# A change to a kernel

A Trainium2 kernel in raw Bass. Each change is traced through the code before it is run; then its result is given, and at the end why.

## The inputs

From the reference program:

~~~python
kernel_name = 'mk_hybrid_d1_jaxref_r8_2201d9'
~~~

The reference program's inputs, by name, type and shape:

~~~text
L0_attn_a_x: float32 [1, 1024, 512]
L0_attn_a_in_proj_w: float32 [18560, 512]
L0_attn_a_conv_w: float32 [10240, 1, 4]
L0_attn_a_conv_b: float32 [10240]
L0_attn_a_dt_bias: float32 [128]
L0_attn_a_A_log: float32 [128]
L0_attn_a_D: float32 [128]
L0_attn_a_norm_w: float32 [8192]
L0_attn_a_out_proj_w: float32 [512, 8192]
L0_attn_b_w_attn: float32 [1536, 512]
L0_attn_b_w_proj: float32 [512, 512]
L0_attn_b_adapter_wte: float32 [10, 512]
L0_attn_b_gating: float32 [1]
L0_ffn_gate_w: float32 [16, 512]
L0_ffn_u: float32 [896, 512]
L0_ffn_g: float32 [896, 512]
L0_ffn_d: float32 [512, 896]
~~~

## The kernel

This version passes the check below. Parts that the changes do not touch are left out, as marked.

~~~python
from contextlib import ExitStack
import numpy as np
import concourse.bass as bass
from concourse import mybir
F32 = mybir.dt.float32
BF16 = mybir.dt.bfloat16
F32R = mybir.dt.float32r
ALU = mybir.AluOpType
ACT = mybir.ActivationFunctionType
AX = mybir.AxisListType.X
P = 128
T, C = 1024, 512
NT = T // P
KC = C // P
HEADS, HP, NS, G = 128, 64, 128, 8
HG = HEADS // G
# ... lines 17 to 25 left out
PARTS = 3
RK = 2 * PARTS
PR = PARTS * HG
# ... lines 29 to 33 left out
F = E * FI
FT = F // P
FH = F // 2
AH, AD = 32, 16
AT = 10
SK = 6 * AD
NEG = -1.0e30
class Signal:
    def __init__(self, ctx, nc, name):
        self.sem = ctx.enter_context(nc.semaphore(name))
# ... lines 44 to 47 left out
    def wait(self, eng, n):
        if isinstance(n, int) and n <= 0:
            return
        eng.wait_ge(self.sem, n + 1 + self.base)
def build(nc, A, out, debug=None):
# ... lines 53 to 56 left out
    qk_dram = nc.dram_tensor("qk_scratch", [2, AH, SK, T], BF16).ap()
    with ExitStack() as top:
# ... lines 59 to 64 left out
        xr = sb(top, "xr", [P, NT, C])
# ... lines 66 to 71 left out
        xn = sb(top, "xn", [P, 2, C])
        BANK = [top.enter_context(nc.psum_tensor(f"bank{i}", [P, 512], F32)) for i in range(8)]
        turned = sem(top, "turned")
        s_w, s_wd = sem(top, "d_ffn"), sem(top, "d_ffn_down")
        with ExitStack() as ahead:
            wgu = sb(ahead, "wgu", [P, KC, 2, F])
            wd = sb(ahead, "wd", [P, FT, C])
            wr = sb(ahead, "wr", [P, KC, E])
        FW = (wgu, wd, wr, s_w, s_wd)
        mixer(nc, A, FW, xr, ident, identb, nhalf, stat, mv, rstd, xn, BANK, pack_dram, rows_dram, ecum_dram, skip_dram, sb, sig, sem, turned, debug)
        sb(top, "wgu_kept", [P, KC, 2, F])
        sb(top, "wd_kept", [P, FT, C])
# ... lines 84 to 102 left out
def mixer(nc, A, FW, xr, ident, identb, nhalf, stat, mv, rstd, xn, BANK, pack_dram, rows_dram, ecum_dram, skip_dram, sb, sig, sem, turned, debug):
    with ExitStack() as ctx:
# ... lines 105 to 107 left out
        TILES = [t for c, (lo, hi) in enumerate(SHARE)
# ... lines 109 to 167 left out
        wo = sb(ctx, "wo", [P, JT, C])
# ... lines 169 to 195 left out
        s_set = sem(ctx, "m_set")
# ... lines 197 to 202 left out
        def per_head(h, c, o, n=HG, h0=0):
            return pk[:, h, c, o + h0:o + h0 + n].unsqueeze(2).broadcast_to([P, n, HP])
# ... lines 205 to 219 left out
        def pe_tile(pe, p, kind, i, bank):
            q = number(p, kind, i)
            s, tok = q % WR, slice(p[1] * HALF, (p[1] + 1) * HALF)
            dv_lo.wait(pe, q + 1)
            for k in range(KC):
                for m, (w, x) in enumerate(((wh, xh), (wh, xl), (wl, xh))):
# ... lines 226 to 228 left out
        def pe_pre(pe, g, z):
# ... lines 230 to 234 left out
            tok = slice(c * P, (c + 1) * P)
# ... lines 236 to 250 left out
        def pe_diff(pe, g, z, quarters):
# ... lines 252 to 254 left out
            for q in quarters:
                ac_mn.wait(pe, 4 * n + q - 1)
                for i in range(QH):
                    hh = slice((q * QH + i) * P, (q * QH + i + 1) * P)
# ... lines 259 to 269 left out
        def pe_slot(pe, g, z, tiles, bank, last):
            n = 8 * g + z
            h, c = z // CH, z % CH
            tok = slice(c * P, (c + 1) * P)
# ... lines 274 to 361 left out
        def tiles_of(g, z):
            h, c = z // CH, z % CH
            if isinstance(g, int) and g == G - 1 and h == 1:
# ... lines 365 to 378 left out
        def ac_high(act, q):
# ... lines 380 to 383 left out
            nc.scalar.copy(wh[:, q % WR, :, :], raws[q % RR]).then_inc(ac_hi.sem, 1)
# ... lines 385 to 421 left out
        def ac_slot(act, g, z, tiles, bank, last):
# ... lines 423 to 426 left out
            def copy(r):
                if r < len(mine):
                    TILE_BANK[(step[1], mine[r])] = bank()
                    ac_tile_copy(act, step, mine[r])
# ... lines 431 to 459 left out
            copy(0)
# ... lines 461 to 466 left out
            copy(1)
# ... lines 468 to 470 left out
            copy(2)
            tanh(1)
            copy(3)
# ... lines 474 to 476 left out
        def ac_tile_copy(act, p, i):
# ... lines 478 to 484 left out
            if h == 0:
                nc.scalar.copy(raw[:, r, 0:3], zero3[:, 0:3]).then_inc(ac_raw.sem, 1)
                nc.scalar.copy(tail[:, j, 0:3], ps[:, HALF - 3:HALF]).then_inc(ac_tail.sem, 1)
            else:
                ac_tail.wait(act, p[0] * PT + i + 1)
                nc.scalar.copy(raw[:, r, 0:3], tail[:, j, 0:3]).then_inc(ac_raw.sem, 1)
            nc.scalar.copy(raw[:, r, 3:3 + HALF], ps[:, :]).then_inc(ac_raw.sem, 1)
# ... lines 492 to 524 left out
        def dv_low(dve, q):
# ... lines 526 to 529 left out
            nc.vector.tensor_tensor(wl[:, q % WR, :, :], raws[q % RR], wh[:, q % WR, :, :], ALU.subtract).then_inc(dv_lo.sem, 1)
# ... lines 531 to 546 left out
        def dv_masked(dve, g, z, quarters):
            n = 8 * g + z
            dv_sm.wait(dve, 2 * n + 2)
            for q in quarters:
                ac_ex.wait(dve, 4 * n + q + 1)
                e3 = em[:, q, :].rearrange("p (h l) -> p h l", h=QH)
                nc.vector.tensor_tensor(e3, e3, BC[:, z % 2, 0:P].unsqueeze(1).broadcast_to([P, QH, P]),
# ... lines 554 to 561 left out
        def dv_slot(dve, g, z, tiles, bank, last):
# ... lines 563 to 601 left out
            if z < NT - 1:
                for u in range(2):
                    cols = slice(u * 512, (u + 1) * 512)
                    pe_st.wait(dve, skip_last(g, z, 2) + u + 1)
                    if z > 0:
                        po_s1.wait(dve, skip_both(g, z) + 1)
                        nc.vector.tensor_tensor(st[:, cols], st[:, cols], BY[u][:, :], ALU.add).then_inc(dv_st.sem, 1)
                    else:
                        pe_yo.wait(dve, skip_first(g, 0, 2))
                        nc.vector.tensor_copy(st[:, cols], BY[u][:, :]).then_inc(dv_st.sem, 1)
# ... lines 612 to 650 left out
        def po_taps(pool, g, h):
            pool.wait_ge(d_cw[h], 16 * g + 16)
            dv_cv.wait(pool, TAP * ((2 * g + h - 1) * PT) if h else TAP * (2 * g - 1) * PT)
            nc.gpsimd.tensor_tensor(cwh[:, h, :, :], cw[:, h, :, :],
                                    half1[:, :].unsqueeze(2).broadcast_to([P, PT, TAPS + 1]), ALU.mult).then_inc(po_cw.sem, 1)
# ... lines 656 to 695 left out
        with nc.Block() as block:
            @block.sync
            def _(sp):
                for i, (lo, hi) in enumerate(XCUT):
# ... lines 700 to 714 left out
                def load_decay(g, z):
                    for side in range(2):
                        sp.dma_start(EC[64 * side:64 * side + 64, :].rearrange("p (j t) -> p j t", j=JT),
                                     ecum_dram[bass.ds(g * HG, HG), z * P:(z + 1) * P].rearrange("(j s) t -> s j t", s=2)
                                     [side:side + 1].broadcast_to([64, JT, P])).then_inc(d_ec, 16)
# ... lines 720 to 751 left out
                sp.wait_ge(s_set, 3)
# ... lines 753 to 759 left out
                def slot_loads(g, z, end):
# ... lines 761 to 766 left out
                    if end and z == NT - 2:
                        wgu, wd, wr, s_w, s_wd = FW
                        pe_P.wait(sp, LAST_TILE)
                        sp.dma_start(wr[:, :, :], A["gate_w"]).then_inc(s_w, 16)
                        sp.dma_start(wgu[:, :, :, :], A["w_gu"]).then_inc(s_w, 16)
# ... lines 772 to 796 left out
            def _(pool):
# ... lines 798 to 808 left out
                for z in range(NT):
                    cols = slice(z * P, (z + 1) * P)
                    pool.wait_ge(ln_xt, 2 * (z + 1))
                    nc.gpsimd.tensor_tensor(xl[:, :, cols], xnT[:, :, cols], xh[:, :, cols], ALU.subtract).then_inc(p_ch, 1)
                def prologue(bank):
                    nc.gpsimd.memset(zero3[:, :], 0.0).then_inc(s_set, 1)
                    nc.gpsimd.memset(RW[:, :, :], 0.0).then_inc(s_set, 1)
                    pool.wait_ge(s_set, 2)
                    nc.gpsimd.memset(RW[0:RK, :, :], 1.0).then_inc(s_set, 1)
                    nc.gpsimd.memset(half1[:, :], 0.5).then_inc(s_set, 1)
                    nc.gpsimd.memset(ones1[:, :], 1.0).then_inc(s_set, 1)
                    pool.wait_ge(s_set, 5)
# ... lines 821 to 824 left out
            def _(pe):
# ... lines 826 to 857 left out
                def prologue(bank):
                    pe.wait_ge(ln_xt, 2 * NT)
                    pe.wait_ge(p_ch, 2 * NT)
                    for q, (kind, i) in enumerate(TILES):
# ... lines 862 to 878 left out
            def _(act):
# ... lines 880 to 884 left out
                for i, n in enumerate(("dt_bias", "A_log", "D")):
                    act.dma_start(rows[:, i, :], A[n].rearrange("(a n) -> a n", a=1).broadcast_to([P, HEADS])).then_inc(s_c, 16)
                for z in range(NT):
                    act.wait_ge(ln_ps, z + 1)
                    for dst in (xnT, xh):
                        nc.scalar.copy(dst[:, :, z * P:(z + 1) * P],
# ... lines 891 to 904 left out
                def prologue(bank):
# ... lines 906 to 913 left out
                    for q, (kind, i) in enumerate(TILES):
                        if q == 2:
                            decays()
                            act.wait_ge(s_set, 5)
# ... lines 918 to 935 left out
            def _(dve):
# ... lines 937 to 947 left out
                for z in range(NT):
# ... lines 949 to 954 left out
                    nc.vector.tensor_scalar(xn[:, z % 2, :], xr[:, z, :], mv[:, z % 2, 0:1],
                                            rstd[:, z % 2:z % 2 + 1], ALU.subtract, ALU.mult).then_inc(ln_xn, 1)
                def softplus_argument():
                    dve.wait_ge(s_c, 16 * 7)
                    dve.wait_ge(dt_ps, 1)
                    bias = rows[:, 0, :].unsqueeze(1).broadcast_to([P, CH, HEADS])
# ... lines 961 to 973 left out
                def step_decay():
# ... lines 975 to 980 left out
                    chain(nc.vector.scalar_tensor_tensor(
                        rem[:, :].rearrange("p (z h) -> p z h", z=NT), dt[:, :].rearrange("p (z h) -> p z h", z=NT),
                        -1.0, rows[:, 1, :].unsqueeze(1).broadcast_to([P, NT, HEADS]), ALU.mult, ALU.mult))
                def decay_parts():
# ... lines 985 to 989 left out
                    for i in range(2):
                        nc.vector.tensor_copy(v3[:, i * 512:(i + 1) * 512], BANK[6 + i][:, :])
                        o = nc.vector.tensor_tensor(v1[:, i * 512:(i + 1) * 512], BANK[6 + i][:, :],
                                                    cum[:, i * 512:(i + 1) * 512], ALU.subtract)
# ... lines 994 to 998 left out
                    for i in range(PARTS):
                        chain(nc.vector.tensor_copy(part[:, 0, i, :], src[:, :]))
                        if i < PARTS - 1:
                            chain(nc.vector.tensor_tensor(rem[:, :], src[:, :], part[:, 0, i, :], ALU.subtract))
# ... lines 1003 to 1007 left out
                    for side in range(2):
                        half = slice(64 * side, 64 * side + 64)
# ... lines 1010 to 1013 left out
                def prologue(bank):
# ... lines 1015 to 1021 left out
                    for q, (kind, i) in enumerate(TILES):
                        if q == 2:
                            decay_parts()
                            dve.wait_ge(s_set, 5)
# ... lines 1026 to 1042 left out
def norm_transpose(eng, kind, S, xr, ident, nhalf, stat, mv, rstd, xn, xnT, banks):
# ... lines 1044 to 1052 left out
    for z in range(NT):
        r = z % 2
        if kind == "vector":
# ... lines 1056 to 1060 left out
            eng.tensor_scalar(xn[:, r, :], xr[:, z, :], mv[:, r, 0:1], rstd[:, r:r + 1],
                              ALU.subtract, ALU.mult).then_inc(S["xn"], 1)
# ... lines 1063 to 1072 left out
        elif kind == "scalar":
            eng.wait_ge(S["ps"], z + 1)
            eng.copy(xnT[:, :, z * P:(z + 1) * P],
                     banks[r][:, :].rearrange("p (k t) -> p k t", k=KC)).then_inc(S["xt"], 1)
def ffn(nc, A, FW, SG, xr, ident, nhalf, stat, mv, rstd, xn, BANK, sb, sig, sem, tag, out=None):
    wgu, wd, wr, s_w, s_wd = FW
    with ExitStack() as ctx:
# ... lines 1080 to 1087 left out
        gh = b("wgu_hi", [P, KC, 2, F], F32R)
        gl = b("wgu_lo", [P, KC, 2, F], F32R)
        dh = b("wd_hi", [P, FT, C], F32R)
        dl = b("wd_lo", [P, FT, C], F32R)
        DCUT = [slice(2 * i, min(2 * i + 2, FT)) for i in range(4)]
# ... lines 1093 to 1114 left out
        (v_st, p_rs, v_xn, t_x, a_x, t_r, t_g, t_u, v_m, a_e, v_r, a_th, v_sg, v_u, p_h, t_h, a_h, t_o, v_o,
         p_xl, v_hl, a_w, v_wl, p_wl) = (
# ... lines 1117 to 1141 left out
        with nc.Block() as block:
            @block.tensor
            def _(pe):
                def front(z, r):
                    if not isinstance(z, int) or z >= 2:
                        turn_h(z - 2, r)
                    elif z == 1:
                        p_wl.wait(pe, 4)
                    v_xn.wait(pe, z + 1)
                    v_m.wait(pe, z)
                    a_e.wait(pe, z)
                    for k in range(KC):
                        mm = nc.tensor.transpose(BX[:, k * P:(k + 1) * P], xn[:, r, k * P:(k + 1) * P], ident[:, :])
                    mm.then_inc(t_x.sem, 1)
                def mid(z, r):
                    if isinstance(z, int) and z == 0:
                        pe.wait_ge(s_w, 32)
                    a_x.wait(pe, 2 * z + 2)
                    for k in range(KC):
# ... lines 1161 to 1170 stand in the diff
                                    mm = nc.tensor.matmul(banks[u][:, 0:FH], left[:, r, k, :],
                                                          right[:, k, which, u * FH:(u + 1) * FH],
                                                          start=(k == 0 and i == 0), stop=(k == KC - 1 and i == 2))
                            mm.then_inc(s.sem, 1)
                def turn_h(z, r):
                    p_h.wait(pe, z + 1)
                    for u in range(2):
                        v_hl.wait(pe, 2 * z + u - 1)
                        for j in range(4 * u, min(4 * u + 4, FT)):
                            mm = nc.tensor.transpose(BH[u][:, (j % 4) * P:(j % 4 + 1) * P],
                                                     hh[:, r, j * P:(j + 1) * P], ident[:, :])
                        mm.then_inc(t_h.sem, 1)
                def back(z, r):
                    if isinstance(z, int) and z >= NT - 2:
                        turn_h(z, r)
                    v_o.wait(pe, z)
                    for j in range(FT):
                        if j % 4 == 0:
                            a_h.wait(pe, 2 * z + j // 4 + 1)
                        for i, right in enumerate((dh, dl)):
# ... lines 1191 to 1198 left out
            def _(act):
                def front(z, r):
                    if not isinstance(z, int) or z >= 2:
# ... lines 1202 to 1204 left out
                    for dst in (xT, xh):
                        nc.scalar.copy(dst[:, r, :, :], BX[:, :].rearrange("p (k t) -> p k t", k=KC)).then_inc(a_x.sem, 1)
                def mid(z, r):
                    v_m.wait(act, z + 1)
                    v_r.wait(act, NR * z)
                    nc.scalar.activation(pr[:, :], BX[:, 0:E], ACT.Exp, bias=nm[:, :], accum_out=sm[:, 0:1])\
                        .then_inc(a_e.sem, 1)
                    p_h.wait(act, z - 1)
                    for u in range(2):
                        t_g.wait(act, 2 * z + u + 1)
                        nc.scalar.activation(th[:, r, u * FH:(u + 1) * FH], BG[u][:, 0:FH], ACT.Tanh, scale=0.5)\
                            .then_inc(a_th.sem, 1)
                def back(z, r):
                    if isinstance(z, int) and z >= NT - 2:
                        take_h(z, r)
                def take_h(z, r):
                    t_o.wait(act, z)
                    for u in range(2):
                        t_h.wait(act, 2 * z + u + 1)
                        n = min(4, FT - 4 * u)
                        nc.scalar.copy(hTh[:, 4 * u:4 * u + n, :],
# ... lines 1226 to 1233 stand in the diff
                        act.wait_ge(s_wd, 16)
                        for cut in DCUT:
                            nc.scalar.copy(dh[:, cut, :], wd[:, cut, :]).then_inc(a_w.sem, 1)
                steps(act, first_front, mid, back, (a_x, a_e, a_th, a_h))
            @block.gpsimd
            def _(pool):
                nc.gpsimd.iota(rev[:, :], [[-1, E]], base=E, channel_multiplier=0,
                               allow_small_or_imprecise_dtypes=True).then_inc(s_rev, 1)
                def front(z, r):
                    v_st.wait(pool, 3 * z + 3)
                    nc.gpsimd.tensor_tensor(rstd[:, r:r + 1], rstd[:, r:r + 1], nhalf[:, :], ALU.pow).then_inc(p_rs.sem, 1)
                def mid(z, r):
                    pass
                def back(z, r):
                    v_u.wait(pool, 2 * z + 2)
                    v_r.wait(pool, NR * z + NR)
                    t_h.wait(pool, 2 * (z - 1))
                    nc.gpsimd.tensor_tensor(hh[:, r, :].rearrange("p (e i) -> p e i", e=E),
                                            th[:, r, :].rearrange("p (e i) -> p e i", e=E),
                                            wt[:, r, :].unsqueeze(2).broadcast_to([P, E, FI]), ALU.mult).then_inc(p_h.sem, 1)
                def lo(z, r):
                    a_x.wait(pool, 2 * z + 2)
                    nc.gpsimd.tensor_tensor(xl[:, r, :, :], xT[:, r, :, :], xh[:, r, :, :], ALU.subtract).then_inc(p_xl.sem, 1)
# ... lines 1257 to 1260 left out
                for i, cut in enumerate(DCUT):
                    a_w.wait(pool, KC + i + 1)
                    nc.gpsimd.tensor_tensor(dl[:, cut, :], wd[:, cut, :], dh[:, cut, :], ALU.subtract).then_inc(p_wl.sem, 1)
# ... lines 1264 to 1275 left out
            def _(dve):
                def front(z, r):
# ... lines 1278 to 1285 left out
                    nc.vector.tensor_scalar(xn[:, r, :], tile(z), mv[:, r, 0:1], rstd[:, r:r + 1],
                                            ALU.subtract, ALU.mult).then_inc(v_xn.sem, 1)
                def mid(z, r):
# ... lines 1289 to 1298 left out
                    if isinstance(z, int) and z == 0:
# ... lines 1300 to 1318 left out
                def late(z, r):
                    V = nc.vector
                    for u in range(2):
                        tu = th[:, r, u * FH:(u + 1) * FH]
                        a_th.wait(dve, 2 * z + u + 1)
                        V.scalar_tensor_tensor(tu, tu, 1.0, BG[u][:, 0:FH], ALU.add, ALU.mult).then_inc(v_sg.sem, 1)
                    for u in range(2):
                        tu = th[:, r, u * FH:(u + 1) * FH]
                        t_u.wait(dve, 2 * z + u + 1)
                        v_sg.wait(dve, 2 * z + u + 1)
                        V.tensor_tensor(tu, tu, BU[u][:, 0:FH], ALU.mult).then_inc(v_u.sem, 1)
                def back(z, r):
                    t_o.wait(dve, z)
                    for u in range(2):
                        n = min(4, FT - 4 * u)
                        a_h.wait(dve, 2 * z + u + 1)
                        nc.vector.tensor_tensor(hTl[:, 4 * u:4 * u + n, :], BH[u][:, 0:n * P].rearrange("p (j t) -> p j t", j=n),
                                                hTh[:, 4 * u:4 * u + n, :], ALU.subtract).then_inc(v_hl.sem, 1)
                    t_o.wait(dve, z + 1)
# ... lines 1338 to 1346 stand in the diff
            if out is not None:
                @block.sync
                def _(sp):
                    with sp.Fori(0, NT // 2) as i:
                        for r in range(2):
                            z = 2 * i + r
                            dst = out[bass.ds(z * P, P), :]
                            v_o.wait(sp, z + 1)
                            sp.dma_start(dst, tile(z)).then_inc(s_out[r], 16)
                    for r in range(2):
                        sp.wait_ge(s_out[r], 16 * (NT // 2))
def attention(nc, A, xr, ident, identb, nhalf, stat, mv, rstd, xn, BANK, qk_dram, sb, sig, sem, turned):
    PJ = [(j, P * (NT - j)) for j in range(NT)]
    OFF = [sum(n for _, n in PJ[:j]) for j in range(NT)]
    TOT = sum(n for _, n in PJ)
    with ExitStack() as ctx:
        V = sb(ctx, "at_v", [P, NT, AH, AD + 1])
        y = sb(ctx, "at_y", [P, NT, C])
        wp = sb(ctx, "at_wp", [P, KC, C])
        negm = sb(ctx, "at_negm", [P, 2, P], BF16)
        s_cst = sem(ctx, "at_dconst")
        with ExitStack() as c0:
            xnT = sb(c0, "at_xnT", [P, KC, T])
            wa = sb(c0, "at_wa", [P, KC, 3 * C])
# ... lines 1371 to 1378 left out
            adT = sb(c0, "at_adT", [P, KC, AT])
            ad8 = sb(c0, "at_ad8", [P, KC, 8, AT])
            bm1 = sb(c0, "at_bm1", [P, 8, AT])
            bm2 = sb(c0, "at_bm2", [8 * AT, P])
            akb = sb(c0, "at_akb", [P, KC, 8 * AT])
            avb = sb(c0, "at_avb", [8 * AT, KC, P])
            gat = sb(c0, "at_gat", [P, 1])
            es = sb(c0, "at_es", [P, 2, AH, AT])
            mx = sb(c0, "at_mx", [P, 2, AH])
            eT = sb(c0, "at_eT", [8 * AT, 2, 4, P])
            names = ("stat", "rstd", "xn", "ps", "xt")
            S = {n: sem(c0, "at_ln_" + n) for n in names}
            (d_w, d_c, t_q, a_q, t_p, v_ch, a_hi, a_mid, v_q, t_v, a_v, t_ak, v_ak, t_av, v_av, v_ad8,
             t_as, v_as, a_as, t_eT, a_eT, t_ya, a_ya, d_cc) = (sem(c0, "at_" + n) for n in (
                 "d_w", "d_c", "pe_q", "ac_q", "pe_perm", "dv_ch", "ac_hi", "ac_mid", "dv_part", "pe_v", "ac_v",
                 "pe_ak", "dv_ak", "pe_av", "dv_av", "dv_ad8", "pe_as", "dv_as", "ac_as", "pe_eT", "ac_eT", "pe_ya", "ac_ya", "d_cc"))
            d_pt = [sem(c0, f"at_d_part{i}") for i in range(2)]
            v_res = sem(c0, "at_dv_res")
            def split(eng, t):
# ... lines 1398 to 1402 left out
                eng.copy(part[:, r, 0, :], src).then_inc(a_hi, 1)
                eng.wait_ge(v_res, t + 1)
                eng.copy(part[:, r, 1, :], res[:, :]).then_inc(a_mid, 1)
# ... lines 1406 to 1412 left out
            with nc.Block() as block:
                @block.sync
                def _(sp):
                    sp.dma_start(wa[:, :, :], A["w_attn"]).then_inc(d_w, 16)
                    sp.dma_start(cs[:, :, :], A["cossin"]).then_inc(d_c, 16)
                    sp.dma_start(rot[:, :], A["rot"]).then_inc(d_c, 16)
                    sp.dma_start(adT[:, :, :], A["adapter"]).then_inc(d_cc, 16)
                    sp.dma_start(bm1[:, :, :], A["bm1"]).then_inc(d_cc, 16)
                    sp.dma_start(bm2[:, :], A["bm2"]).then_inc(d_cc, 16)
                    sp.dma_start(gat[:, :], A["gating"].rearrange("(a n) -> a n", a=1).broadcast_to([P, 1])).then_inc(d_cc, 16)
# ... lines 1423 to 1429 left out
                        for i, slot in WHERE[w]:
                            dst = qk_dram[w, (t % KC) * 8:(t % KC) * 8 + 8, slot * AD:(slot + 1) * AD, :]
                            sp.dma_start(dst, part[:, r, i, :]).then_inc(d_pt[r], 16)
                    for r in range(2):
                        sp.wait_ge(d_pt[r], 16 * 6 * KC)
                @block.gpsimd
                def _(pool):
                    norm_transpose(nc.gpsimd, "gpsimd", S, xr, ident, nhalf, stat, mv, rstd, xn, xnT, BANK[0:2])
                @block.tensor
                def _(pe):
                    norm_transpose(nc.tensor, "tensor", S, xr, ident, nhalf, stat, mv, rstd, xn, xnT, BANK[0:2])
                    pe.wait_ge(S["xt"], NT)
                    pe.wait_ge(d_w, 16)
                    pe.wait_ge(d_c, 32)
                    def perm(m):
                        pe.wait_ge(a_q, m + 1)
# ... lines 1446 to 1453 stand in the diff
                            mm = nc.tensor.matmul(BANK[2 + m % 2][:, :], wa[:, k, t * P:(t + 1) * P],
                                                  xnT[:, k, hf * 512:(hf + 1) * 512], start=(k == 0), stop=(k == KC - 1))
# ... lines 1456 to 1472 stand in the diff
                    def project(z):
                        if z >= 2:
                            pe.wait_ge(a_v, z - 1)
                        for k in range(KC):
                            mm = nc.tensor.matmul(BANK[6 + z % 2][:, :], xnT[:, k, z * P:(z + 1) * P], wa[:, k, 2 * C:3 * C],
                                                  start=(k == 0), stop=(k == KC - 1))
                        mm.then_inc(t_v, 1)
                    def scores(z):
                        if z >= 2:
                            pe.wait_ge(v_as, less_max(z - 2))
                        for t in range(KC):
                            mm = nc.tensor.matmul(BANK[z % 2][:, t * 8 * AT:(t + 1) * 8 * AT], qr[:, t, z * P:(z + 1) * P],
                                                  akb[:, t, :], start=True, stop=True)
                        mm.then_inc(t_as, 1)
                    def values(z):
                        pe.wait_ge(a_eT, z + 1)
                        if z >= 2:
                            pe.wait_ge(a_ya, z - 1)
                        for t in range(KC):
                            mm = nc.tensor.matmul(BANK[4 + z % 2][:, t * P:(t + 1) * P], eT[:, z % 2, t, :], avb[:, t, :],
# ... lines 1493 to 1502 stand in the diff
                        for t in range(KC):
                            mm = nc.tensor.transpose(BANK[2 + z % 2][0:8 * AT, t * P:(t + 1) * P],
                                                     es[:, z % 2, 8 * t:8 * t + 8, :].rearrange("p h a -> p (h a)"), ident[:, :])
                        mm.then_inc(t_eT, 1)
                        if z:
                            values(z - 1)
                    values(NT - 1)
                @block.scalar
                def _(act):
                    norm_transpose(nc.scalar, "scalar", S, xr, ident, nhalf, stat, mv, rstd, xn, xnT, BANK[0:2])
                    for m in range(4 * KC):
                        act.wait_ge(t_q, m + 1)
                        if m >= 2:
                            act.wait_ge(t_p, m - 1)
                            act.wait_ge(v_ch, 3 * (m - 2) + 1)
                        nc.scalar.copy(q0[:, m % 2, :], BANK[2 + m % 2][:, :]).then_inc(a_q, 1)
# ... lines 1519 to 1521 left out
                    act.wait_ge(v_ad8, 2)
                    def exps(z):
                        act.wait_ge(v_as, less_max(z))
                        nc.scalar.activation(es[:, z % 2, :, :], es[:, z % 2, :, :], ACT.Exp, scale=float(C) ** -0.5).then_inc(a_as, 1)
                    def take_y(z):
                        act.wait_ge(t_ya, z + 1)
                        nc.scalar.copy(y[:, z, :], BANK[4 + z % 2][:, :]).then_inc(a_ya, 1)
                    exps(0)
                    for z in range(NT):
                        if z + 1 < NT:
                            exps(z + 1)
                        act.wait_ge(t_v, z + 1)
                        nc.scalar.copy(V[:, z, :, 0:AD], BANK[6 + z % 2][:, :].rearrange("p (h d) -> p h d", d=AD)).then_inc(a_v, 1)
                        act.wait_ge(t_eT, z + 1)
                        if z >= 2:
                            act.wait_ge(t_ya, z - 1)
                        nc.scalar.copy(eT[:, z % 2, :, :], BANK[2 + z % 2][0:8 * AT, :].rearrange("p (t q) -> p t q", t=4)).then_inc(a_eT, 1)
                        if z:
                            take_y(z - 1)
                    take_y(NT - 1)
                @block.vector
                def _(dve):
                    norm_transpose(nc.vector, "vector", S, xr, ident, nhalf, stat, mv, rstd, xn, xnT, BANK[0:2])
                    dve.wait_ge(d_cc, 64)
# ... lines 1546 to 1553 stand in the diff
                        if t >= KC + 1 and hf == 0:
                            dve.wait_ge(a_hi, t)
                        nc.vector.tensor_tensor(dst, q0[:, m % 2, :], cs[:, 0, cols], ALU.mult).then_inc(v_ch, 1)
                        dve.wait_ge(t_p, m + 1)
                        nc.vector.tensor_tensor(t0[:, :], BANK[4 + m % 2][:, :], cs[:, 1, cols], ALU.mult).then_inc(v_ch, 1)
                        dve.wait_ge(v_ch, 3 * m + 2)
                        nc.vector.tensor_tensor(dst, dst, t0[:, :], ALU.add).then_inc(v_ch, 1)
                        dve.wait_ge(v_ch, 3 * m + 3)
                        if hf == 1:
                            r = t % 2
                            dve.wait_ge(a_hi, t + 1)
                            dve.wait_ge(a_mid, t) if t else None
                            nc.vector.tensor_tensor(res[:, :], rotated(t), part[:, r, 0, :], ALU.subtract).then_inc(v_res, 1)
                            dve.wait_ge(v_res, t + 1)
# ... lines 1568 to 1581 stand in the diff
                        dve.wait_ge(t_as, z + 1)
                        nc.vector.tensor_reduce(mx[:, z % 2, :], asc, AX, ALU.max).then_inc(v_as, 1)
                        dve.wait_ge(v_as, less_max(z) - 1)
                        if z >= 2:
                            dve.wait_ge(t_eT, z - 1)
                        nc.vector.tensor_tensor(es[:, z % 2, :, :], asc, wide(mx[:, z % 2, :]), ALU.subtract).then_inc(v_as, 1)
                    def weigh(z):
                        m, e = mx[:, z % 2, :], es[:, z % 2, :, :]
                        dve.wait_ge(a_as, z + 1)
                        dve.wait_ge(v_as, less_max(z))
                        nc.vector.tensor_reduce(m, e, AX, ALU.add).then_inc(v_as, 1)
                        dve.wait_ge(v_as, weighted(z) - 3)
                        nc.vector.reciprocal(m, m).then_inc(v_as, 1)
                        dve.wait_ge(v_as, weighted(z) - 2)
                        nc.vector.tensor_scalar(m, m, gat[:, :], None, ALU.mult).then_inc(v_as, 1)
                        dve.wait_ge(v_as, weighted(z) - 1)
                        nc.vector.tensor_tensor(e, e, wide(m), ALU.mult).then_inc(v_as, 1)
                    subtract(0)
                    for z in range(NT):
                        if z + 1 < NT:
                            subtract(z + 1)
                        weigh(z)
                    dve.wait_ge(v_as, weighted(NT - 1))
        with ExitStack() as c1:
            KM = SK + PARTS
            QS = 4
            qT = sb(c1, "at_qT", [KM, QS, T], BF16)
            kT = sb(c1, "at_kT", [KM, QS, T], BF16)
# ... lines 1610 to 1612 left out
            mz = sb(c1, "at_mz", [P, NT, KM + 1], BF16)
# ... lines 1614 to 1623 left out
            d_q = [sem(c1, f"at_d_q{r}") for r in range(2)]
            s_set = sem(c1, "at_set")
            BST, BS = BANK[0:3], BANK[3:6]
            BM, BYT = BANK[6], BANK[7]
            SC = float(AD) ** -0.5
            def pieces(lo, hi):
                return [(lo + o, min(512, hi - lo - o), o // 512) for o in range(0, hi - lo, 512)]
            S1_FROM = [sum(len(pieces(0, (k + 1) * P)) for k in range(i)) for i in range(NT + 1)]
            NS_ = S1_FROM[NT]
            MX = NS_ + 1
            S2_FROM = [sum(len(pieces(k * P, T)) for k in range(j)) for j in range(NT + 1)]
            assert NS_ % 3 == 0 and S2_FROM[NT] == NS_
            with nc.Block() as block:
                @block.sync
                def _(sp):
                    def load(h, k):
# ... lines 1640 to 1646 stand in the diff
                        load(k, k)
                    for i in range(AH // QS - 1):
                        for k in range(QS):
                            h = QS * i + k
                            t_st.wait(sp, NS_ * (h + 1))
                            sp.sem_inc(turned, 1)
                            sp.wait_ge(d_q[k % 2], 16 * (h - k) + 32 * (k // 2) + 64)
                            load(h + QS, k)
                def heads(eng, first, body, last, signals):
                    for s in signals:
                        s.prime(eng)
                    if first:
                        first()
                    for h in range(AH - 1):
                        body(h, h % QS)
# ... lines 1662 to 1668 stand in the diff
                    pool.wait_ge(s_set, 4)
                    def take(h, k):
                        t_pv.wait(pool, h - 1)
                        nc.gpsimd.tensor_copy(vz[:, k % 2, :, 0:AD + 1], V[:, :, bass.ds(h, 1), :].rearrange("p z o d -> p z (o d)"))\
                            .then_inc(po_v.sem, 1)
                    def split(h, k):
                        k %= 2
                        v_mx.wait(pool, MX * (h + 1))
                        t_m.wait(pool, h)
                        part = lambda i: mz[:, :, SK + i]
                        nc.gpsimd.tensor_tensor(part(0), nm[:, k, :], one[:, :], ALU.mult).then_inc(po_mp.sem, 1)
                        po_mp.wait(pool, 4 * h + 1)
                        nc.gpsimd.tensor_tensor(nr[:, k, :], nm[:, k, :], part(0), ALU.subtract).then_inc(po_mp.sem, 1)
                        po_mp.wait(pool, 4 * h + 2)
                        nc.gpsimd.tensor_tensor(part(1), nr[:, k, :], one[:, :], ALU.mult).then_inc(po_mp.sem, 1)
                        po_mp.wait(pool, 4 * h + 3)
                        nc.gpsimd.tensor_tensor(part(2), nr[:, k, :], part(1), ALU.subtract).then_inc(po_mp.sem, 1)
# ... lines 1686 to 1688 left out
                    def body(h, k):
                        take(h, k)
                        if not isinstance(h, int) or h < AH - 2:
# ... lines 1692 to 1694 left out
                def _(pe):
                    def s1(h, k, i):
# ... lines 1697 to 1699 left out
                        for m, (c0_, n, b_) in enumerate(pieces(0, (i + 1) * P), S1_FROM[i]):
                            v_mx.wait(pe, MX * h + m - (2 if m >= 3 else 3))
                            diag = c0_ + n == (i + 1) * P
                            mm = nc.tensor.matmul(BS[m % 3][:, 0:n], qT[0:SK, k, i * P:(i + 1) * P], kT[0:SK, k, c0_:c0_ + n],
# ... lines 1704 to 1707 left out
                    def s2(h, k, j):
                        if j == 0:
                            a_mr.wait(pe, h + 1)
                        for m, (c0_, n, b_) in enumerate(pieces(j * P, T), S2_FROM[j]):
                            a_ex.wait(pe, NS_ * h + m - 2)
                            diag = c0_ == j * P
                            mm = nc.tensor.matmul(BST[m % 3][:, 0:n], kT[0:KM, k, j * P:(j + 1) * P], qT[0:KM, k, c0_:c0_ + n],
# ... lines 1715 to 1718 left out
                    def m_rows(h):
# ... lines 1720 to 1722 left out
                        bm = BM[0:KM, :].bitcast(BF16)
                        for i in range(NT):
                            mm = nc.tensor.transpose(bm[:, i * P:(i + 1) * P], mz[:, i, 0:KM], identb[:, :])
                        mm.then_inc(t_m.sem, 1)
                    def pv(h, r, blocks):
                        for g, b, j in blocks:
                            if (g, b, j) == PV1[0]:
                                po_v.wait(pe, h + 1)
                                a_ex.wait(pe, NS_ * h + NS_)
                                a_y.wait(pe, h)
                            q0_ = max(j * P, b * 512)
                            n = (b + 1) * 512 - q0_
                            c = OFF[j] + q0_ - j * P
                            mm = nc.tensor.matmul(BYT[VZ * g:VZ * (g + 1), 512 - n:], vz[:, r, j, :], PT_[:, r, c:c + n],
                                                  start=((g, b, j) in OPENS), stop=((g, b, j) in ENDS))
                            if (g, b, j) == PV3[-1]:
                                mm.then_inc(t_pv.sem, 1)
                    PV1 = [(0, 1, 0), (1, 1, 1), (2, 1, 3), (3, 0, 0)]
                    PV2 = [(0, 1, 5), (1, 1, 2), (2, 1, 4), (3, 0, 1)]
# ... lines 1742 to 1748 stand in the diff
                        v_y.wait(pe, 2 * h)
                        for i in range(NT // 2):
                            mm = nc.tensor.transpose(BM[:, i * P:(i + 1) * P], yT_[:, i * P:(i + 1) * P], ident[:, :])
                        mm.then_inc(t_y.sem, 1)
                    def first():
                        pe.wait_ge(s_cst, 32)
                        for i in range(NT):
                            s1(0, 0, i)
                        m_rows(0)
                        for i in range(NT):
                            s1(1, 1, i)
                    def body(h, k):
                        known = isinstance(h, int)
                        before = not known or h >= 1
                        for i in range(NT):
                            s2(h, k, i)
# ... lines 1765 to 1768 left out
                            if before and i in AMONG:
                                pv(h - 1, (k - 1) % 2, AMONG[i])
                            if i == 3 and (not known or h >= 2):
                                turn(h - 2)
                    def last(h, k):
                        body(h, k)
                        pv(h, k % 2, PV1 + PV2 + PV3)
# ... lines 1776 to 1779 left out
                def _(act):
                    def m_row(h, k):
                        t_m.wait(act, h + 1)
                        t_st.wait(act, NS_ * (h - QS + 1))
                        nc.scalar.copy(qT[SK:KM, k % QS, :], BM[SK:KM, :].bitcast(BF16)).then_inc(a_mr.sem, 1)
                    def exps(h, k):
                        t_pv.wait(act, h - 1)
                        for j, n in PJ:
                            for m, (c0_, m_, b_) in enumerate(pieces(0, n), S2_FROM[j]):
# ... lines 1789 to 1791 left out
                            if j == 2 and (not isinstance(h, int) or h < AH - 1):
                                m_row(h + 1, k + 1)
                    def take_y(h):
                        t_pv.wait(act, h + 1)
                        t_y.wait(act, h)
                        nc.scalar.copy(yT_[:, :], BYT[:, :]).then_inc(a_y.sem, 1)
                    def first():
                        m_row(0, 0)
                    def body(h, k):
                        if not isinstance(h, int) or h >= 2:
# ... lines 1802 to 1807 left out
                    act.wait_ge(s_set, 3)
                    heads(act, first, body, last, (a_ex, a_mr, a_y))
                @block.vector
                def _(dve):
                    def maxima(h, k, between=None):
                        k %= 2
                        po_mp.wait(dve, 4 * (h - 1))
                        for i in range(NT):
                            if i == 5 and between is not None:
                                output(between)
                            for m, (c0_, n, b_) in enumerate(pieces(0, (i + 1) * P), S1_FROM[i]):
# ... lines 1819 to 1824 left out
                    def output(h):
# ... lines 1826 to 1833 left out
                        nc.vector.tensor_tensor(yo[:, :, :], yp[:, :, 0:AD],
                                                ri[:, :].unsqueeze(2).broadcast_to([P, NT, AD]), ALU.mult).then_inc(v_y.sem, 1)
# ... lines 1836 to 1841 left out
                    def body(h, k):
                        if isinstance(h, int) and h >= AH - 2:
                            output(h - 2)
                        else:
                            maxima(h + 2, k, h - 2 if not isinstance(h, int) or h >= 2 else None)
# ... lines 1847 to 1850 left out
                    dve.wait_ge(s_set, 2)
                    heads(dve, first, body, last, (v_mx, v_y, v_ri))
        with ExitStack() as c2:
            yT = sb(c2, "at_yT", [P, 2, KC, P])
            t_t, a_t, t_o, v_o = (sem(c2, "at_" + n) for n in ("pe_yT", "ac_yT", "pe_out", "dv_out"))
            with nc.Block() as block:
# ... lines 1857 to 1876 left out
                def _(act):
                    for z in range(NT):
# ... lines 1879 to 1881 left out
                        nc.scalar.copy(yT[:, z % 2, :, :], BANK[z % 2][:, :].rearrange("p (k t) -> p k t", k=KC)).then_inc(a_t, 1)
# ... lines 1883 to 1887 left out
def kernel(**inputs):
# ... lines 1889 to 1893 left out
    return r.results[0]["out_dram"].reshape(1, T, C)
def layouts(inputs):
    f = {k[3:]: np.asarray(v) for k, v in inputs.items()}
    w = f["attn_a_in_proj_w"]
    it = G * GC
    kpm = lambda a: a.reshape(*a.shape[:-1], KC, P)
    gate = kpm(w[:it].reshape(G, GC, C)).transpose(0, 3, 2, 1)
    hs = w[it:2 * it].reshape(G, JT, P, C)
    bm = w[2 * it:2 * it + G * NS].reshape(G, 1, NS, C)
    cm = w[2 * it + G * NS:2 * it + 2 * G * NS].reshape(G, 1, NS, C)
# ... lines 1904 to 1908 left out
    rows, cols = np.arange(PR)[:, None], np.arange(HG * P)[None, :]
# ... lines 1910 to 1916 left out
    return {
        "x": f["attn_a_x"].reshape(T, C),
        "w_hs": tiles, "w_gate": gate,
        "w_dt": d2(w[2 * it + 2 * G * NS:]),
        "w_out": f["attn_a_out_proj_w"].T.reshape(G, JT, P, C).transpose(0, 2, 1, 3),
# ... lines 1922 to 1928 left out
        "w_down": f["ffn_d"].T.reshape(FT, P, C).transpose(1, 0, 2),
# ... lines 1930 to 1933 left out
        "bm1": np.repeat((np.arange(P)[:, None] // AD == np.arange(8)[None, :]).astype(np.float32)[:, :, None], AT, 2),
        "bm2": (np.arange(8 * AT)[:, None] // AT == np.arange(P)[None, :] // AD).astype(np.float32),
        "negm": bf(np.stack([np.triu(np.full((P, P), NEG, np.float32), 1), np.tril(np.full((P, P), NEG, np.float32), -1)], 1)),
        "selb": bf(rows % HG == cols // P),
    }
def program(nc, inputs, debug=()):
# ... lines 1940 to 1943 left out
    out = nc.dram_tensor("out_dram", [T, C], F32, kind="ExternalOutput").ap()
    dbg = {n: nc.dram_tensor("dbg_" + n, [T, C], F32, kind="ExternalOutput").ap() for n in debug} if debug else None
    build(nc, A, out, dbg)
    return arrays
~~~

## The check

Each version is built for the chip and then run in the instruction-level simulator with its race detector on. The run must end, and the outputs must be finite and agree with the reference within bounds. A version can fail by a data race, a semaphore race, a deadlock, NaN or inf, wrong values, a read of memory that it has not written, or a refusal by the build. The simulator fills memory that was never written with NaN and refuses most reads of bytes that still belong to an earlier tile. The race detector takes semaphore waits and drains, with what follows from them, as order. Queue order serves between TensorE's matmuls and transposes, except in the row-tile case below; on another engine it does not order a compute instruction's write after an earlier compute instruction's read, whatever the distance. It also counts as data races, when nothing orders them, two engines on one PSUM bank and 32-partition quadrant, reads included; two matmuls from different row tiles of one tiling mode into one bank and quadrant; and two Pool instructions in which different Q7 cores both read or both write the same 16 partitions, the cores being counted from each operand's start partition. A wait on an engine's compute instruction covers its earlier compute instructions. Most reads of SBUF or PSUM bytes last written under another tensor's name are refused, padding included.

## Change 1, to the kernel above

~~~diff
--- before.py
+++ after.py
@@ -1161,10 +1161,10 @@
                         mm = nc.tensor.matmul(BX[:, 0:E], xT[:, r, k, :], wr[:, k, :], start=(k == 0), stop=(k == KC - 1))
                     mm.then_inc(t_r.sem, 1)
                     p_xl.wait(pe, z + 1)
-                    if isinstance(z, int) and z == 0:
-                        v_wl.wait(pe, KC)
                     for which, banks, s, free in ((0, BG, t_g, v_sg), (1, BU, t_u, v_u)):
                         for u in range(2):
+                            if isinstance(z, int) and z == 0:
+                                v_wl.wait(pe, 2 * which + u + 1)
                             free.wait(pe, 2 * z + u - 1)
                             for k in range(KC):
                                 for i, (left, right) in enumerate(((xh, gh), (xh, gl), (xl, gh))):
@@ -1226,8 +1226,9 @@
                                        BH[u][:, 0:n * P].rearrange("p (j t) -> p j t", j=n)).then_inc(a_h.sem, 1)
                 a_w.prime(act)
                 act.wait_ge(s_w, 32)
-                for k in range(KC):
-                    nc.scalar.copy(gh[:, k, :, :], wgu[:, k, :, :]).then_inc(a_w.sem, 1)
+                for which, u in ((0, 0), (0, 1), (1, 0), (1, 1)):
+                    cols = slice(u * FH, (u + 1) * FH)
+                    nc.scalar.copy(gh[:, :, which, cols], wgu[:, :, which, cols]).then_inc(a_w.sem, 1)
                 def first_front(z, r):
                     front(z, r)
                     if isinstance(z, int) and z == 0:
@@ -1338,9 +1339,10 @@
                     nc.vector.tensor_tensor(tile(z), BO[:, :], tile(z), ALU.add).then_inc(v_o.sem, 1)
                 def first_mid(z, r):
                     if isinstance(z, int) and z == 0:
-                        for k in range(KC):
-                            a_w.wait(dve, k + 1)
-                            nc.vector.tensor_tensor(gl[:, k, :, :], wgu[:, k, :, :], gh[:, k, :, :], ALU.subtract)\
+                        for i, (which, u) in enumerate(((0, 0), (0, 1), (1, 0), (1, 1))):
+                            cols = slice(u * FH, (u + 1) * FH)
+                            a_w.wait(dve, i + 1)
+                            nc.vector.tensor_tensor(gl[:, :, which, cols], wgu[:, :, which, cols], gh[:, :, which, cols], ALU.subtract)\
                                 .then_inc(v_wl.sem, 1)
                     mid(z, r)
                 steps(dve, front, first_mid, back, (v_st, v_xn, v_m, v_r, v_sg, v_u, v_o, v_wl, v_hl), late)
@@ -1446,8 +1448,22 @@
                         if m >= 2:
                             pe.wait_ge(v_ch, 3 * (m - 2) + 2)
                         nc.tensor.matmul(BANK[4 + m % 2][:, :], rot[:, :], q0[:, m % 2, :], start=True, stop=True).then_inc(t_p, 1)
+                    def adapters():
+                        pe.wait_ge(d_cc, 64)
+                        pe.wait_ge(v_ad8, 1)
+                        for t in range(KC):
+                            for k in range(KC):
+                                mm = nc.tensor.matmul(BANK[6][:, t * 16:t * 16 + AT], wa[:, k, C + t * P:C + (t + 1) * P],
+                                                      adT[:, k, :], start=(k == 0), stop=(k == KC - 1))
+                        mm.then_inc(t_ak, 1)
+                        for k in range(KC):
+                            mm = nc.tensor.matmul(BANK[7][0:8 * AT, :], ad8[:, k, :, :].rearrange("p h a -> p (h a)"),
+                                                  wa[:, k, 2 * C:3 * C], start=(k == 0), stop=(k == KC - 1))
+                        mm.then_inc(t_av, 1)
                     for m in range(4 * KC):
                         t, hf = m // 2, m % 2
+                        if m == 3 * KC:
+                            adapters()
                         if m >= 2:
                             pe.wait_ge(a_q, m - 1)
                         for k in range(KC):
@@ -1456,17 +1472,6 @@
                         mm.then_inc(t_q, 1)
                         if m:
                             perm(m - 1)
-                    pe.wait_ge(d_cc, 64)
-                    pe.wait_ge(v_ad8, 1)
-                    for t in range(KC):
-                        for k in range(KC):
-                            mm = nc.tensor.matmul(BANK[6][:, t * 16:t * 16 + AT], wa[:, k, C + t * P:C + (t + 1) * P],
-                                                  adT[:, k, :], start=(k == 0), stop=(k == KC - 1))
-                    mm.then_inc(t_ak, 1)
-                    for k in range(KC):
-                        mm = nc.tensor.matmul(BANK[7][0:8 * AT, :], ad8[:, k, :, :].rearrange("p h a -> p (h a)"),
-                                              wa[:, k, 2 * C:3 * C], start=(k == 0), stop=(k == KC - 1))
-                    mm.then_inc(t_av, 1)
                     perm(4 * KC - 1)
                     pe.wait_ge(v_ak, 1)
                     pe.wait_ge(v_av, 1)
@@ -1493,10 +1498,11 @@
                                                   start=True, stop=True)
                         mm.then_inc(t_ya, 1)
                     scores(0)
+                    project(0)
                     for z in range(NT):
                         if z + 1 < NT:
                             scores(z + 1)
-                        project(z)
+                            project(z + 1)
                         pe.wait_ge(v_as, weighted(z))
                         if z >= 2:
                             pe.wait_ge(a_eT, z - 1)
@@ -1546,8 +1552,19 @@
                     dve.wait_ge(d_c, 32)
                     nc.vector.tensor_copy(ad8[:, :, :, :], adT[:, :, :].unsqueeze(2).broadcast_to([P, KC, 8, AT])).then_inc(v_ad8, 1)
                     nc.vector.memset(V[:, :, :, AD:AD + 1], 1.0).then_inc(v_ad8, 1)
+                    def adapters():
+                        dve.wait_ge(t_ak, 1)
+                        for t in range(KC):
+                            o = nc.vector.tensor_tensor(akb[:, t, :].rearrange("p (h a) -> p h a", h=8), bm1[:, :, :],
+                                                        BANK[6][:, t * 16:t * 16 + AT].unsqueeze(1).broadcast_to([P, 8, AT]), ALU.mult)
+                        o.then_inc(v_ak, 1)
+                        dve.wait_ge(t_av, 1)
+                        nc.vector.tensor_tensor(avb[:, :, :], BANK[7][0:8 * AT, :].rearrange("p (t c) -> p t c", t=KC),
+                                                bm2[:, :].unsqueeze(1).broadcast_to([8 * AT, KC, P]), ALU.mult).then_inc(v_av, 1)
                     for m in range(4 * KC):
                         t, hf = m // 2, m % 2
+                        if m == 3 * KC + 2:
+                            adapters()
                         cols = slice(hf * 512, (hf + 1) * 512)
                         dst = rotated(t)[:, cols]
                         dve.wait_ge(a_q, m + 1)
@@ -1568,14 +1585,6 @@
                             dve.wait_ge(a_mid, t + 1)
                             nc.vector.tensor_tensor(part[:, r, 2, :], res[:, :], part[:, r, 1, :], ALU.subtract).then_inc(v_q, 1)
                             dve.wait_ge(v_q, t + 1)
-                    dve.wait_ge(t_ak, 1)
-                    for t in range(KC):
-                        o = nc.vector.tensor_tensor(akb[:, t, :].rearrange("p (h a) -> p h a", h=8), bm1[:, :, :],
-                                                    BANK[6][:, t * 16:t * 16 + AT].unsqueeze(1).broadcast_to([P, 8, AT]), ALU.mult)
-                    o.then_inc(v_ak, 1)
-                    dve.wait_ge(t_av, 1)
-                    nc.vector.tensor_tensor(avb[:, :, :], BANK[7][0:8 * AT, :].rearrange("p (t c) -> p t c", t=KC),
-                                            bm2[:, :].unsqueeze(1).broadcast_to([8 * AT, KC, P]), ALU.mult).then_inc(v_av, 1)
                     wide = lambda ap: ap.unsqueeze(2).broadcast_to([P, AH, AT])
                     def subtract(z):
                         asc = BANK[z % 2][:, 0:AH * AT].rearrange("p (h a) -> p h a", a=AT)
@@ -1640,7 +1649,6 @@
                         for w, dst in ((0, qT), (1, kT)):
                             sp.dma_start(dst[0:SK, k % QS, :], qk_dram[w, bass.ds(h, 1)].rearrange("o r t -> (o r) t"))\
                                 .then_inc(d_q[k % 2], 16)
-                    sp.wait_ge(s_set, 2)
                     for k in range(QS):
                         if k >= 2:
                             sp.wait_ge(d_q[k % 2], 32 * (k // 2))
@@ -1662,7 +1670,7 @@
                     last(AH - 1, QS - 1)
                 @block.gpsimd
                 def _(pool):
-                    nc.gpsimd.memset(kT[:, :, :], 1.0).then_inc(s_set, 1)
+                    nc.gpsimd.memset(kT[SK:KM, :, :], 1.0).then_inc(s_set, 1)
                     nc.gpsimd.memset(mz[:, :, :], 0.0).then_inc(s_set, 1)
                     nc.gpsimd.memset(vz[:, :, :, :], 0.0).then_inc(s_set, 1)
                     nc.gpsimd.memset(one[:, :], 1.0).then_inc(s_set, 1)
@@ -1742,7 +1750,7 @@
                     PV3 = [(0, 1, 6), (1, 1, 7), (3, 0, 2), (3, 0, 3)]
                     OPENS = PV1
                     ENDS = [(0, 1, 6), (1, 1, 7), (2, 1, 4), (3, 0, 3)]
-                    AMONG = {2: PV1, 4: PV2, 6: PV3}
+                    AMONG = {4: PV1 + PV2 + PV3}
                     def turn(h):
                         a_y.wait(pe, h + 1)
                         a_mr.wait(pe, h + 4 if not isinstance(h, int) else min(h + 4, AH))
~~~

### Trace

1. The hunks, in order. KC = 4, NT = 8, SK = 96, KM = 99, QS = 4.
- H1: the PE wait `v_wl.wait(pe, KC)` becomes `v_wl.wait(pe, 2 * which + u + 1)` inside the loops; touches `gh`, `gl`.
- H2: ScalarE copies `gh` by (which, u) instead of by k; `a_w`.
- H3: VectorE forms `gl` by (which, u); `a_w`, `v_wl`.
- H4, H5: the PE adapter matmuls move to m = 12; BANK[6], BANK[7], `d_cc`, `v_ad8`, `t_ak`, `t_av`.
- H6: `project` runs one step ahead; BANK[6 + z % 2], `a_v`, `t_v`.
- H7, H8: the VectorE adapter products move to m = 14; `akb`, `avb`, `v_ak`, `v_av`.
- H9: `sp.wait_ge(s_set, 2)` is removed.
- H10: the `kT` memset shrinks to partitions 96:99.
- H11: all twelve `pv` blocks are issued at i = 4; BYT, `PT_`, `a_ex`, `a_y`, `t_pv`.

2. H2, H3, counts. There are still four copies, so `a_w` reaches 4 before the `dh` copies, and the pool's `a_w.wait(pool, KC + i + 1)` still names `dh` cut i. `a_w.wait(dve, i + 1)` names the copy of the same (which, u) slice that the subtract reads. The four slices cover `[:, :, 0:2, 0:F]` because FH = F // 2 and the matmuls read only `u * FH:(u + 1) * FH`. Both operands are three-dimensional SBUF patterns starting at partition 0.

3. H1. At z = 0 the group (0,0) waits `v_wl` 1, (0,1) waits 2, (1,0) waits 3, (1,1) waits 4. Each reads `right[:, k, which, u*FH:(u+1)*FH]` for all k, exactly the slice i = 2*which + u. `gh` is ordered through the chain `a_w` then `v_wl`. VectorE issues all four subtracts before `mid`, waiting only on ScalarE's first copies, so no cycle forms. For z >= 1 PE has already passed the wait for 4.

4. H4, H5. At m = 12 PE waits `d_cc` 64 and `v_ad8` 1; VectorE raises `v_ad8` before its m loop. Does anything else use banks 6 and 7 then? The m loop uses banks 2 to 5 and the norm uses 0 and 1. The four t groups in BANK[6] run one after another, and the Trainium skill, "PSUM — Partial Sum Buffer", states that a first matmul clears the written-bits and leaves the data, so finished groups keep their sums. `wa` is covered by `pe.wait_ge(d_w, 16)`.

5. H7, H8. At m = 14 VectorE waits `t_ak` 1 and `t_av` 1. PE reaches m = 12 after `perm(10)`, which needs `v_ch` 3*8+2 from VectorE's m = 8, so both signals arrive with no dependence on m = 14. Can the BANK[6] read overlap PE writes to BANK[6]? The next write is `project(0)`, behind `pe.wait_ge(v_ak, 1)` and `pe.wait_ge(v_av, 1)`, which stay after `perm(15)`.

6. A wait that went with the move. Formerly `v_ak` was raised after VectorE's whole m loop, so `scores(0)` read `qr[:, t, ...]` behind every rotation write. Now `v_ak` fires before m = 14 and covers VectorE work through m = 13; `perm(15)` covers `v_ch` 41, the second op of m = 13. `scores` reads t = 0..3, which matches m = 0..7, the q tiles. Tile 7 (m = 14, 15) is a k tile. The definition of `rotated` is left out; by the printed `t >= KC + 1` guard the later tiles go to a reused buffer, and the q tiles are finished before `v_ak`. `scores(0)` writes BANK[0], last read before `S["xt"]` reached NT. `values(0)` writes BANK[4], last read by VectorE at m = 14, and `values(1)` BANK[5], read at m = 15; both follow `pe.wait_ge(v_as, weighted(z))`, raised after the loop. The transposes into BANK[2] and BANK[3] follow `perm(15)`, which waited `a_q` 16.

7. H6. `project(0)` writes BANK[6]; `project(1)` at z = 0 writes BANK[7], behind `v_av`. At z = 1, `project(2)` waits `a_v` 1. ScalarE at z = 0 does `exps(1)`, needing `less_max(1)` from `scores(1)`, already issued, then waits `t_v` 1 and copies. At z = 4, `project(5)` waits `a_v` 4, ScalarE's trip 3: it needs `t_eT` 3 and `take_y(1)` from trip 2 (`values(1)` is issued at PE trip 2) and `exps(4)`. `subtract(4)` needs `t_as` 5 and `t_eT` 3, both issued before PE trip 4. At z = 6, `project(7)` waits `a_v` 6; eight projections in all. No cycle.

8. H10. The memset starts at partition 96, a quadrant start, with 3 partitions of bf16 in SBUF. Rows 0:96 of `kT` are written by `dma_start(dst[0:SK, k % QS, :], ...)`, and `s2` reads `kT[0:KM]`: DMA rows plus memset rows. The PE read of rows 96:99 follows `a_mr`, which ScalarE raises after `act.wait_ge(s_set, 3)`. Is there a Pool pair with different cores on the same 16 partitions? Counted from its start, this memset has core 0 writing partitions 96 to 98. The next memset, `mz[:, :, :]`, has core 6 writing partitions 96 to 111, with no wait between them; `vz` and `one` follow likewise. The check counts two Pool instructions in which different Q7 cores both write the same 16 partitions, cores counted from each operand's start partition. The Trainium skill, "GPSIMD Engine Reference", warns that consecutive Pool instructions are no barrier between cores. Formerly all four memsets started at partition 0, so the cores matched. The first wait, `pool.wait_ge(s_set, 4)`, comes after all four. Nothing printed orders the pair, and the four lines are consecutive in the diff. This is a race by the stated rule, on every schedule.

9. H9. The loads write `qT[0:96]` and `kT[0:96]`, now disjoint from the memset at 96:99, so the removed wait is not needed for those bytes. The earlier users of that SBUF space and the writers of `qk_dram` are in the previous block, whose SP ends on `d_pt`.

10. H11. At i = 4 of head h, PV1[0] waits `po_v` h, `a_ex` NS_*h and `a_y` h-1 for head h-1. `take_y(h-2)` needs `t_y` h-2, raised by `turn(h-3)` in the previous body. `turn(h-2)` at i = 3 waits `a_y` h-1, the same count, now just earlier than the blocks. `s2(h, 3)` needs `exps(h)`, which waits `t_pv` h-1, from the previous body. The block order is unchanged and each g keeps its own quadrant. `exps(h+1)` needs `t_pv` h, raised at i = 4 rather than 6. No cycle in the printed lines.

11. Weighing. Steps 2 to 7, 9 and 10 close on printed waits, with `rotated` unseen. Step 8 does not close: the memset at partition 96 and the following full-height memsets write the same 16-partition group from different cores unordered. The build should accept the operand, and the run reaches this point without an earlier fault. The forecast is a data race on the Pool engine at the start of the second attention block; a pass needs the detector to treat the pair more narrowly than the rule reads.

Verdict before the run: it fails with a data race (chance of passing: 22 in 100).

### Result

The version failed with a data race.

~~~text
RaceCondition: Serialization hazard (Pool instruction with Q7 core 0 writing SBUF partitions 96-111 then Pool instruction with Q7 core 6 writing SBUF partitions 96-111): the earlier instruction is Pool instruction #257 and engine Pool is only synchronized with Pool instructions through #256 when the current instruction issues; two Q7 cores both reading, or both writing, the same 16 SBUF partitions at the same time can corrupt data and hang the Pool engine (seen on trn2 hardware). Make the Pool engine wait for the earlier instruction's completion before it issues the current one.
Earlier instruction:
I-26542 :  PL Memset out=[dt.bfloat16@at_kT_set+393216:[[4096, 3], [1, 4096]]] mode=Const constant=16256  update:S[at_set]++1
Current instruction:
I-26543 :  PL Memset out=[dt.bfloat16@at_mz_set:[[800, 128], [1, 800]]] mode=Const constant=0  update:S[at_set]++1
~~~

## Trying a fix

Step 8 found this fault. Pool #257 is the `kT[SK:KM, :, :]` memset, core 0 writing partitions 96 to 98; the current instruction is the `mz` memset, core 6 on 96-111. Pool is synchronized only through #256, so a wait for `s_set` 1 must separate them.

~~~diff
--- before.py
+++ after.py
@@ -1672,4 +1672,5 @@
                 def _(pool):
                     nc.gpsimd.memset(kT[SK:KM, :, :], 1.0).then_inc(s_set, 1)
+                    pool.wait_ge(s_set, 1)
                     nc.gpsimd.memset(mz[:, :, :], 0.0).then_inc(s_set, 1)
                     nc.gpsimd.memset(vz[:, :, :, :], 0.0).then_inc(s_set, 1)
~~~

The wait names the `kT` memset's own increment, so `mz`, `vz` and `one` all start after core 0 has finished, and those three share start partition 0. No count of `s_set` changes, and the increment precedes the wait, so no cycle arises. This rests on Pool alone raising `s_set`, as `pool.wait_ge(s_set, 4)` after four memsets suggests. The remaining risk is a later fault from the reordered `pv` blocks or the unseen `rotated`, but their printed waits close. Chance of passing: 86 in 100.

The patched version passed the check.

The run confirms that the wait on `s_set` removes the reported fault and that no second one shows in the simulator; the patched version was not run on a chip. The patch cures the fault and gives up only the overlap of the `kT` memset with the memsets behind it. The forecast inferred from the count of 4 that Pool alone raises `s_set`, since lines are left out. No run tested a hunk alone.

## Why change 1 failed

The rule comes from the check: two Pool instructions in which different Q7 cores write the same 16 partitions need an order between them, even when the tensors differ, and the cores are counted from each operand's start partition. Before the change `memset(kT[:, :, :], 1.0)` started at partition 0, so every group met the same core in all four memsets. The Trainium skill, "GPSIMD Engine Reference", says that consecutive Pool instructions are no barrier between cores.

On a chip, the message reports that such a pair can corrupt data and hang the Pool engine, as seen on trn2.

The trace in hindsight. The forecast was right, and step 8 decided it by naming the pair of memsets and their cores. Step 11's doubt about a narrower detector is settled for this pair: the detector reports it. The patched version differs from the failing one only by the added wait, so the other hunks, taken together, hide no fault that the simulator catches. Step 6 rested on the left-out `rotated` and guessed at a reused buffer. Step 9 took the order across blocks on trust, and step 10 relied on partly left-out PE and ScalarE lines.

To carry over. When a change moves the start partition of a Pool operand, count the Q7 cores from that start and compare them with the other Pool instructions that no wait orders against it. If different cores both write, or both read, the same 16-partition group, even in different tensors, a semaphore wait or a drain must order the two instructions.
